# A change to a kernel

A Trainium2 kernel in raw Bass. Each change is traced through the code before it is run; then its result is given, and at the end why.

## The inputs

From the reference program:

~~~python
kernel_name = 'mk_adaln_d1_jaxref_r8_2db6c0'
_drawn_inputs = setup_inputs
def setup_inputs(seed: int=0):
    np.random.seed(seed)
    _w = jnp.asarray
    def _L0_attn_setup():
        import jax, jax.numpy as jnp
        import numpy as np
        BH = 32
        BW = 32
        key = jax.random.key(seed)
        k1, k2, k3, k4 = jax.random.split(key, 4)
        B, S, K, N = (2, 256, 512, 512)
        data = jax.random.normal(k1, (B, S, K), dtype=jnp.float32)
        weight = jax.random.normal(k2, (N, K), dtype=jnp.float32) * 0.02
        bias = jax.random.normal(k3, (N,), dtype=jnp.float32) * 0.02
        Nb, Kb = (N // BH, K // BW)
        block_on = jax.random.uniform(k4, (Nb, Kb)) < 0.3
        mask = jnp.repeat(jnp.repeat(block_on, BH, axis=0), BW, axis=1).astype(jnp.int32)
        return {'data': data, 'mask': mask, 'weight': weight, 'bias': bias}
    _L0_attn_in = _L0_attn_setup()
    def _L0_ffn_setup():
        import jax, jax.numpy as jnp
        import numpy as np
        DIM = 512
        HID = 1376
        R = 16
        SCALING = 32.0 / 16.0
        def _lora_linear(x, w, a, b):
            base = jnp.einsum('bsd,od->bso', x, w)
            low = jnp.einsum('bsr,or->bso', jnp.einsum('bsd,rd->bsr', x, a), b)
            return base + low * SCALING
        key = jax.random.key(seed)
        ks = jax.random.split(key, 10)
        s_in = 1.0 / np.sqrt(DIM)
        s_hid = 1.0 / np.sqrt(HID)
        return {'x': jax.random.normal(ks[0], (4, 256, DIM), jnp.float32), 'w1': jax.random.normal(ks[1], (HID, DIM), jnp.float32) * s_in, 'w3': jax.random.normal(ks[2], (HID, DIM), jnp.float32) * s_in, 'w2': jax.random.normal(ks[3], (DIM, HID), jnp.float32) * s_hid, 'lora_A1': jax.random.normal(ks[4], (R, DIM), jnp.float32) * s_in, 'lora_B1': jax.random.normal(ks[5], (HID, R), jnp.float32) * 0.02, 'lora_A3': jax.random.normal(ks[6], (R, DIM), jnp.float32) * s_in, 'lora_B3': jax.random.normal(ks[7], (HID, R), jnp.float32) * 0.02, 'lora_A2': jax.random.normal(ks[8], (R, HID), jnp.float32) * s_hid, 'lora_B2': jax.random.normal(ks[9], (DIM, R), jnp.float32) * 0.02}
    _L0_ffn_in = _L0_ffn_setup()
    _L0_c = _w((lambda *s: np.random.randn(*s).astype(np.float32) * 0.05)(2, 512))
    _L0_wmod = _w((lambda *s: np.random.randn(*s).astype(np.float32) * 0.05)(512, 6 * 512) * 512 ** (-0.5))
    _d = {'L0_attn_data': _L0_attn_in['data'], 'L0_attn_mask': _L0_attn_in['mask'], 'L0_attn_weight': _L0_attn_in['weight'], 'L0_attn_bias': _L0_attn_in['bias'], 'L0_ffn_w1': _L0_ffn_in['w1'], 'L0_ffn_w3': _L0_ffn_in['w3'], 'L0_ffn_w2': _L0_ffn_in['w2'], 'L0_ffn_lora_A1': _L0_ffn_in['lora_A1'], 'L0_ffn_lora_B1': _L0_ffn_in['lora_B1'], 'L0_ffn_lora_A3': _L0_ffn_in['lora_A3'], 'L0_ffn_lora_B3': _L0_ffn_in['lora_B3'], 'L0_ffn_lora_A2': _L0_ffn_in['lora_A2'], 'L0_ffn_lora_B2': _L0_ffn_in['lora_B2'], 'L0_c': _L0_c, 'L0_wmod': _L0_wmod}
    _x0 = _d['L0_attn_data']
    _d['L0_attn_data'] = jax.random.normal(jax.random.fold_in(jax.random.key(seed), 1), (2, 512, 512), dtype=_x0.dtype)
    del _x0
    return _d
def setup_inputs(seed=0):
    import zlib
    import numpy as np
    out = dict(_drawn_inputs(seed))
    spreads = {}
    factors = {'L0_attn_bias': 8.0}
    for name, (base, spread) in spreads.items():
        noise = np.random.default_rng([zlib.crc32(name.encode()), seed]).standard_normal(out[name].shape)
        drawn = base * np.exp(spread * noise) if base else spread * noise
        out[name] = jnp.asarray(drawn.astype(out[name].dtype))
    for name, factor in factors.items():
        out[name] = (out[name] * factor).astype(out[name].dtype)
    return out
~~~

## The kernel

This version passes the check below. Parts that the changes do not touch are left out, as marked.

~~~python
from contextlib import ExitStack
import numpy as np
import concourse.bass as bass
from concourse import mybir
P = 128
ALU = mybir.AluOpType
ACT = mybir.ActivationFunctionType
AX = mybir.AxisListType
F32 = mybir.dt.float32
F32R = mybir.dt.float32r
I32 = mybir.dt.int32
B, S, D, HID, R = 2, 512, 512, 1376, 16
# ... lines 13 to 16 left out
KT = D // P
T = S // P
TILES = B * T
NORMS = 2 * TILES
HT = -(-HID // P)
WIDTH = [min(P, HID - j * P) for j in range(HT)]
NB = D // BLOCK
HALF = D // 2
# ... lines 25 to 27 left out
QUAD = 32
SHIFT_A, SCALE_A, GATE_A, SHIFT_F, SCALE_F, GATE_F = range(6)
A2_COLS = -(-HT // 2) * P
# ... lines 31 to 38 left out
LORA_RAW = sum(hi - lo for lo, hi in LORA_CUTS[0:LORA_EARLY])
ROWS = 6
SELECT, UV_SELECT = 0, KT
KEEP_B = UV_SELECT + 2 * QUAD
KEEP_A, KEEP_UV, HALF_ON = KEEP_B + 1, KEEP_B + 2, KEEP_B + 3
CONST_COLS = HALF_ON + 2
# ... lines 45 to 50 stand in the diff
FIRST_MERGES = 2
def side_jobs():
# ... lines 53 to 59 stand in the diff
            jobs.append(("turn", STEP_TURN[s]))
    return jobs
SIDE_JOBS = side_jobs()
SIDE = {job: n for n, job in enumerate(SIDE_JOBS)}
def build(nc, x, x_cols, mask, weight, bias, ffn, lora, c, wmod_ca, wmod_sa, wmod, identity, blocks, consts, out):
    x_rows = x.rearrange("(b p t) d -> b p t d", b=B, p=P)
    out_rows = out.rearrange("b (p t) d -> b p t d", p=P)
    wmod_rows = wmod.rearrange("(k p) n -> p k n", p=P)
    with ExitStack() as ctx:
        def sb(name, shape, dt=F32, at=ctx):
            return at.enter_context(nc.sbuf_tensor(name, shape, dt))
        def sem(name):
            return ctx.enter_context(nc.semaphore(name))
        xt = sb("xt", [P, B, T, D])
        ht_hi = [sb(f"ht_hi{b}", [P, KT, S], F32R) for b in range(B)]
        ht_lo = [sb(f"ht_lo{b}", [P, KT, S], F32R) for b in range(B)]
# ... lines 76 to 84 left out
        shift = sb("shift", [P, KT, B])
        one_plus = sb("one_plus", [P, KT, B])
        stats = sb("stats", [P, 2, 6])
        moments = sb("moments", [P, NORMS, 2])
# ... lines 89 to 91 left out
        def weight_tiles(js, at):
            for j in js:
                up_hi.append(sb(f"w13_hi{j}", [P, KT, 2, WIDTH[j]], F32R, at))
                up_lo.append(sb(f"w13_lo{j}", [P, KT, 2, WIDTH[j]], F32R, at))
                down_hi.append(sb(f"w2_hi{j}", [P, D], F32R, at))
                down_lo.append(sb(f"w2_lo{j}", [P, D], F32R, at))
        up_hi, up_lo, down_hi, down_lo = [], [], [], []
        weight_tiles(range(1), ctx)
        with ExitStack() as early:
# ... lines 101 to 121 left out
            hbuf = sb("hbuf", [P, 2, S], at=early)
# ... lines 123 to 125 left out
        weight_tiles(range(1, HT), ctx)
        bias_sb = gate_row
        mid = [wa[:, t] for t in range(T)] + [work[:, t] for t in range(T)]
        gate_row_a = [mask_sb[:, b].bitcast(F32) for b in range(B)]
        acc = [ctx.enter_context(nc.psum_tensor(f"acc{t}", [P, D], F32)) for t in range(T)]
        up_a = ctx.enter_context(nc.psum_tensor("up_a", [P, S], F32))
        up_b = ctx.enter_context(nc.psum_tensor("up_b", [P, S], F32))
# ... lines 133 to 174 left out
        sa_ready = sem("sa_ready")
# ... lines 176 to 179 left out
        uv_ready = sem("uv_ready")
# ... lines 181 to 184 left out
        norm_rows_ready = sem("norm_rows_ready")
# ... lines 186 to 188 left out
        cols_ready = sem("cols_ready")
# ... lines 190 to 192 left out
        gates_ready = sem("gates_ready")
        gate_spread = sem("gate_spread")
        gate_copied = sem("gate_copied")
        gate_row_loaded = [[sem(f"gate_row_loaded{n}_{b}") for b in range(B)] for n in range(2)]
        stats_ready = sem("stats_ready")
        moments_ready = sem("moments_ready")
        exponent_ready = sem("exponent_ready")
        variance_ready = sem("variance_ready")
        rstd_ready = sem("rstd_ready")
        normed = sem("normed")
        turned = sem("turned")
        h_ready = sem("h_ready")
        high_ready = sem("high_ready")
        low_by_pool = sem("low_by_pool")
        low_by_dve = sem("low_by_dve")
        attn_out = sem("attn_out")
        attn_gated = sem("attn_gated")
        x1_by_pool = sem("x1_by_pool")
        x1_by_dve = sem("x1_by_dve")
# ... lines 212 to 216 left out
        h1_out = sem("h1_out")
        silu_ready = sem("silu_ready")
        h3_out = sem("h3_out")
        g_ready = sem("g_ready")
# ... lines 221 to 233 left out
        def weight_parts(r):
            j, n = divmod(r, 3)
            if n < 2:
                half = slice(n * KT // 2, (n + 1) * KT // 2)
                src = raw[:, r % SLOTS, 0:KT * WIDTH[j]].rearrange("p (k m n) -> p k m n", k=KT // 2, m=2)
                return src, up_hi[j][:, half], up_lo[j][:, half]
            return raw[0:WIDTH[j], r % SLOTS], down_hi[j][0:WIDTH[j]], down_lo[j][0:WIDTH[j]]
        def lora_place(n):
            start = sum(hi - lo for lo, hi in LORA_CUTS[n // LORA_EARLY * LORA_EARLY:n])
            return lora_raw[:, start:start + LORA_CUTS[n][1] - LORA_CUTS[n][0]]
        def turn_bank(q):
            return (up_a, up_b, side[0], side[1])[q]
        def merge_bank(r):
            return (up_b, up_a)[r] if r < FIRST_MERGES else side[SIDE[("merge", r)] % 2]
        def x1_done(i):
            by_pool = sum(m in X1_POOL for m in range(i + 1))
            return (x1_by_pool, by_pool) if i in X1_POOL else (x1_by_dve, i + 1 - by_pool)
        def x2_done(n):
            by_pool = sum(m in X2_POOL for m in range(n + 1))
            return (x2_by_pool, by_pool) if n in X2_POOL else (x2_by_dve, n + 1 - by_pool)
        def gate_bank(n):
            return side[SIDE[("gate", 1)] % 2] if n else up_b
        def moments_bank(b):
            return side[SIDE[("moments", 1)] % 2] if b else up_b
        def load_gates(queue, n, b):
            dst = gate_row if n else gate_row_a[b]
            for q in range(KT):
                row = q * QUAD + b
                queue.dma_start(dst[:, q * P:(q + 1) * P],
# ... lines 263 to 266 left out
        def _(sp):
# ... lines 268 to 297 left out
            for r in range(3 * HT):
# ... lines 299 to 301 left out
                elif r == 4:
                    sp.wait_ge(gates_ready, 1)
# ... lines 304 to 311 left out
            for b in range(B):
                sp.wait_ge(*((down_gated, T) if b else (gates_ready, 2)))
# ... lines 314 to 319 left out
        def _(pool):
# ... lines 321 to 324 left out
            for n, power in enumerate((-0.5, 0.5)):
                nc.gpsimd.memset(exponent[:, n], power).then_inc(exponent_ready, 1)
            def root(n, count, deviation=False):
                pool.wait_ge(moments_ready, n + count)
                at = slice(n, n + count)
                nc.gpsimd.tensor_scalar(rstd[:, at], moments[:, at, 1], EPS, None, ALU.add
                                        ).then_inc(variance_ready, count)
                pool.wait_ge(variance_ready, n + count)
                if deviation:
                    nc.gpsimd.tensor_tensor(moments[:, at, 1], rstd[:, at], exponent[:, 1, 0:count], ALU.pow
# ... lines 335 to 338 left out
            def x_low(k):
                pool.wait_ge(x_high_ready[1], k + 1)
                nc.gpsimd.tensor_tensor(ht_lo[1][:, k], x_chunk(1, k), f32(ht_hi[1][:, k]), ALU.subtract
                                        ).then_inc(x_low_ready[1], 1)
            def low(t):
                pool.wait_ge(high_ready, KT + t + 1)
                src = work[:, t].rearrange("p (k s) -> p k s", k=KT)
                tile = (slice(None), slice(None), slice(t * P, (t + 1) * P))
                nc.gpsimd.tensor_tensor(ht_lo[1][tile], src, f32(ht_hi[1][tile]), ALU.subtract
                                        ).then_inc(low_by_pool, 1)
            def spread(j):
                w = WIDTH[j]
                pool.wait_ge(parts_ready, 1 if j < 2 else LORA_EARLY + 1)
                pool.wait_ge(half_on_ready, 1)
                if j:
                    pool.wait_ge(merge_out, 3 * (j - 1) + 2)
                for n in range(2):
                    nc.gpsimd.tensor_scalar(b13[:, n, 0:w],
                                            f32(parts[:, LORA_B13 + j * P:LORA_B13 + j * P + w]),
                                            half_on[:, n:n + 1], None, ALU.mult).then_inc(b13_ready, 1)
            def add_x1(i):
                pool.wait_ge(attn_gated, i + 1)
                t = ORDER[i]
                nc.gpsimd.tensor_tensor(xt[:, 0, t], mid[t], xt[:, 0, t], ALU.add).then_inc(x1_by_pool, 1)
            def add_x2(n):
                b, t = divmod(n, T)
                pool.wait_ge(down_gated, n + 1)
                nc.gpsimd.tensor_tensor(xt[:, b, t], work[:, t], xt[:, b, t], ALU.add).then_inc(x2_by_pool, 1)
# ... lines 367 to 370 left out
                x_low(k)
            for i in X1_POOL:
                add_x1(i)
            spread(0)
            root(T, 2)
            root(T + 2, 2)
            root(2 * T, T, True)
            spread(1)
            spread(2)
            spread(3)
            spread(4)
            root(3 * T, 2)
            spread(5)
            root(3 * T + 2, 2)
            spread(6)
            low(0)
            spread(7)
            low(1)
            spread(8)
            low(2)
            spread(9)
            low(3)
            spread(10)
# ... lines 394 to 397 left out
        def _(act):
# ... lines 399 to 408 left out
            def ca_evacuate(n):
# ... lines 410 to 413 left out
                nc.scalar.activation(mod_rows[0:rows, 0:P], up_b[0:rows, 0:P], ACT.Copy).then_inc(ca_rows_ready, 1)
            def sa_evacuate():
                act.wait_ge(sa_out, 1)
                act.wait_ge(ca_cols_out, 2)
                nc.scalar.activation(mod_rows[:, 0:P], up_b[:, 0:P], ACT.Copy).then_inc(sa_rows_ready, 1)
            def mod_evacuate():
                act.wait_ge(mod_out, 1)
                act.wait_ge(gates_ready, 1)
                nc.scalar.activation(mod_rows[:], up_b[:, 0:HALF], ACT.Copy).then_inc(mod_rows_ready, 1)
            def x_high(b, k):
                act.wait_ge(xc_loaded[b][k], 16)
                nc.scalar.activation(ht_hi[b][:, k], x_chunk(b, k), ACT.Copy).then_inc(x_high_ready[b], 1)
            def masked_weight_high(b, k):
                act.wait_ge(wa_masked, k + 1)
                act.wait_ge(ca_ready, 2 if k else 1)
                nc.scalar.activation(wa_hi[b][:, k], wa[:, k], ACT.Identity, scale=scale_col(b, k)
                                     ).then_inc(wa_high_ready[b], 1)
            def norm_rows_evacuate(b):
                act.wait_ge(norm_rows_out, b + 1)
                at = slice(b * QUAD, b * QUAD + ROWS)
                nc.scalar.activation(norm_rows[at], moments_bank(b)[at], ACT.Copy).then_inc(norm_rows_ready, 1)
            def uv_high():
                act.wait_ge(uv_selected, 1)
                nc.scalar.activation(uv_parts[:], up_a[0:2 * QUAD], ACT.Copy).then_inc(uv_high_ready, 1)
            def gate_abs(n):
                act.wait_ge(gate_out, n + 1)
                act.wait_ge(*((cols_out, 1) if n else (sa_cols_out, 1)))
                nc.scalar.activation(mod_rows[:, 0:P], gate_bank(n)[:, 0:P], ACT.Abs, scale=2.0
                                     ).then_inc(gate_abs_ready, 1)
            def high(q):
                act.wait_ge(turned, q + 1)
                act.wait_ge(cols_ready, 1)
                act.wait_ge(attn_out, T)
# ... lines 447 to 455 stand in the diff
                act.wait_ge(turned, KT + t + 1)
                act.wait_ge(cols_ready, 1)
                src = side[SIDE[("turn", t)] % 2]
                for k in range(KT):
                    last = nc.scalar.activation(
                        work[:, t, k * P:(k + 1) * P], src[:, k * P:(k + 1) * P], ACT.Identity,
                        bias=shift[:, k, 1:2], scale=one_plus[:, k, 1:2])
                last.then_inc(h_ready, 1)
                act.wait_ge(h_ready, KT + t + 1)
                act.wait_ge(attn_out, TILES)
                nc.scalar.activation(ht_hi[1][:, :, t * P:(t + 1) * P], work[:, t].rearrange("p (k s) -> p k s", k=KT),
                                     ACT.Copy).then_inc(high_ready, 1)
            def weight_high(r):
                act.wait_ge(merged, r + 1)
                src, dst, _ = weight_parts(r)
                nc.scalar.activation(dst, src, ACT.Copy).then_inc(w_high_ready, 1)
            def lora_high(n):
                lo, hi = LORA_CUTS[n]
                act.wait_ge(lora_loaded[n], 16)
                nc.scalar.activation(parts[:, lo:hi], lora_place(n), ACT.Copy).then_inc(parts_high_ready, 1)
# ... lines 476 to 488 left out
            masked_weight_high(1, 3)
            x_high(1, 0)
            sa_evacuate()
# ... lines 492 to 514 stand in the diff
            for n in range(LORA_EARLY, len(LORA_CUTS)):
                lora_high(n)
            for s in range(B * HT):
                w = WIDTH[s % HT]
                more = s + 1 < HT
                act.wait_ge(h1_out, s + 1)
# ... lines 521 to 528 stand in the diff
                act.wait_ge(g_ready, s + 1)
                nc.scalar.activation(g_hi[s % 2][0:w], g[0:w], ACT.Copy).then_inc(g_high_ready, 1)
                if more:
# ... lines 532 to 537 stand in the diff
        def _(dve):
            nc.vector.memset(f32(g_hi[0][:]), 1.0).then_inc(warm_ready, 1)
            def moment(n, src):
                if n >= 2:
# ... lines 542 to 544 left out
                nc.vector.bn_aggr(moments[:, n], stats[:, n % 2]).then_inc(moments_ready, 1)
            def moment_a(b, t):
                dve.wait_ge(x_loaded[b][t], 16)
                moment(NORM_A[b] + t, xt[:, b, t])
            def norm(n, b, t):
                dve.wait_ge(rstd_ready, n + 1)
                nc.vector.tensor_scalar(work[:, t], xt[:, b, t], moments[:, n, 0:1], rstd[:, n:n + 1],
                                        ALU.subtract, ALU.mult).then_inc(normed, 1)
            def norm_parts(b):
                dve.wait_ge(deviation_ready, b + 1)
                at = slice(NORM_A[b], NORM_A[b] + T)
                dve.wait_ge(norm_cols_cleared, 1)
                cols = norm_cols[:, :, b * QUAD:b * QUAD + ROWS].rearrange("p t (v c) -> p t v c", v=2)
                nc.vector.tensor_copy(cols[:, :, :, 0:2], moments[:, at].unsqueeze(3).broadcast_to([P, T, 2, 2])
                                      ).then_inc(norm_high_ready, 1)
                dve.wait_ge(norm_high_ready, b + 1)
                nc.vector.tensor_tensor(cols[:, :, :, 2], moments[:, at], f32(cols[:, :, :, 0]), ALU.subtract
                                        ).then_inc(norm_cols_ready, 1)
            def low(q):
                dve.wait_ge(high_ready, q + 1)
# ... lines 565 to 570 stand in the diff
                                        ).then_inc(x_low_ready[0], 1)
            def columns_ca(n):
                dve.wait_ge(uv_cols_cleared, 1)
                dve.wait_ge(ca_cols_out, n + 1)
                src = up_b[:, 2 * P:3 * P].rearrange("p (k r) -> p k r", k=KT)[:, 1:KT, 0:B] if n else up_b[:, P:P + B]
                scales = uv_cols[:, :, 0:2 * B].rearrange("p k (b v) -> p k b v", v=2)[:, :, :, 0]
                nc.vector.tensor_scalar(scales[:, 1:KT] if n else scales[:, 0], src, 1.0, None, ALU.add
                                        ).then_inc(ca_ready, 1)
            def columns_sa():
                dve.wait_ge(sa_cols_out, 1)
                shifts = uv_cols[:, :, 0:2 * B].rearrange("p k (b v) -> p k b v", v=2)[:, :, :, 1]
                nc.vector.tensor_copy(shifts, up_b[:, P:2 * P].rearrange("p (k r) -> p k r", k=KT)[:, :, 0:B]
                                      ).then_inc(sa_ready, 1)
            def columns_f():
                dve.wait_ge(cols_out, 1)
                src = up_b[:, 0:HALF].rearrange("p (c v h b) -> p v h c b", c=2, v=2, h=2)
                nc.vector.tensor_copy(shift[:].rearrange("p (h c) b -> p h c b", h=2), src[:, 0, :, :, 0:B])
                nc.vector.tensor_scalar(one_plus[:].rearrange("p (h c) b -> p h c b", h=2), src[:, 1, :, :, 0:B],
                                        1.0, None, ALU.add).then_inc(cols_ready, 1)
            def mask_sum(k):
                dve.wait_ge(mask_loaded[k], 16)
                nc.vector.tensor_reduce(mask_part[:, k * NB:(k + 1) * NB],
                                        mask_sb[:, k].rearrange("p (n c) -> p n c", c=BLOCK),
                                        AX.X, ALU.add).then_inc(mask_summed, 1)
            def mask_weight(k):
                blocks = slice(k * NB, (k + 1) * NB)
                dve.wait_ge(mask_out, k + 1)
                nc.vector.tensor_scalar(block_on[:, blocks], up_a[:, blocks], 0.0, None, ALU.is_gt
# ... lines 599 to 602 left out
                nc.vector.tensor_tensor(tile, tile, block_on[:, blocks].unsqueeze(2).broadcast_to([P, NB, BLOCK]),
                                        ALU.mult).then_inc(wa_masked, 1)
            def masked_weight_low(b, k):
                dve.wait_ge(wa_high_ready[b], k + 1)
                nc.vector.scalar_tensor_tensor(wa_lo[b][:, k], wa[:, k], scale_col(b, k), f32(wa_hi[b][:, k]),
                                               ALU.mult, ALU.subtract).then_inc(wa_low_ready[b], 1)
            def uv_sum():
                dve.wait_ge(uv_out, 1)
                dve.wait_ge(bias_loaded, 16 * B)
                nc.vector.tensor_tensor(uv_rows[:], up_a[:], bias_sb[:], ALU.add).then_inc(uv_rows_ready, 1)
            def uv_split():
                dve.wait_ge(uv_high_ready, 1)
                dve.wait_ge(const_loaded, 16)
                nc.vector.scalar_tensor_tensor(uv_parts[:], f32(uv_parts[:]), const[0:2 * QUAD, KEEP_UV:KEEP_UV + 1],
                                               up_a[0:2 * QUAD], ALU.mult, ALU.add).then_inc(uv_ready, 1)
            def gates_of(n):
                dst = (gates_a, gates_f)[n]
                dve.wait_ge(gate_abs_ready, n + 1)
                nc.vector.tensor_scalar(dst[:], gate_bank(n)[:, 0:P], 0.0, -0.5, ALU.is_ge, ALU.add
                                        ).then_inc(gate_sign_ready, 1)
                dve.wait_ge(gate_sign_ready, n + 1)
                nc.vector.scalar_tensor_tensor(dst[:], mod_rows[:, 0:P], 2 * GATE_MIN, dst[:], ALU.max, ALU.mult
                                               ).then_inc(gates_ready, 1)
            def lora_part(n):
                lo, hi = LORA_CUTS[n]
                keep = KEEP_A if n in LORA_A else KEEP_B
                dve.wait_ge(parts_high_ready, n + 1)
                nc.vector.scalar_tensor_tensor(parts[:, lo:hi], f32(parts[:, lo:hi]), const[:, keep:keep + 1],
                                               lora_place(n), ALU.mult, ALU.add).then_inc(parts_ready, 1)
            def attn_gate(b, i):
                t = ORDER[i]
                dve.wait_ge(attn_out, b * T + i + 1)
                dve.wait_ge(rstd_ready, NORM_A[b] + T)
                if b:
                    dve.wait_ge(gate_row_loaded[0][b], 16 * KT)
                    dve.wait_ge(turned, KT)
                else:
                    dve.wait_ge(gate_copied, 1)
                n = NORM_A[b] + t
                nc.vector.scalar_tensor_tensor(mid[b * T + t], attn[b][t][:], rstd[:, n:n + 1], gate_row_a[b],
                                               ALU.mult, ALU.mult).then_inc(attn_gated, 1)
            def add_x1(b, i):
                t = ORDER[i]
                dve.wait_ge(attn_gated, b * T + i + 1)
                nc.vector.tensor_tensor(xt[:, b, t], mid[b * T + t], xt[:, b, t], ALU.add).then_inc(x1_by_dve, 1)
            def merge(r):
                src, _, _ = weight_parts(r)
                rows = WIDTH[r // 3] if r % 3 == 2 else P
                cols = D if r % 3 == 2 else KT * WIDTH[r // 3]
# ... lines 652 to 654 left out
                nc.vector.scalar_tensor_tensor(w, merge_bank(r)[0:rows, 0:cols], SCALING, w,
                                               ALU.mult, ALU.add).then_inc(merged, 1)
            def weight_low(r):
                src, high, low_part = weight_parts(r)
                dve.wait_ge(w_high_ready, r + 1)
                nc.vector.tensor_tensor(low_part, src, f32(high), ALU.subtract).then_inc(w_ready, 1)
            def down_end(n):
                b, t = divmod(n, T)
# ... lines 663 to 666 left out
                nc.vector.tensor_tensor(work[:, t], acc[t][:], gate_row[:], ALU.mult).then_inc(down_gated, 1)
# ... lines 668 to 670 left out
                nc.vector.tensor_tensor(xt[:, b, t], work[:, t], xt[:, b, t], ALU.add).then_inc(x2_by_dve, 1)
# ... lines 672 to 690 left out
            for t in range(T):
                moment_a(0, t)
            masked_weight_low(1, 1)
            norm_parts(0)
# ... lines 695 to 711 stand in the diff
                if i == 1:
                    columns_f()
            merge(0)
            for i in range(2):
                norm(NORM_F[0] + i, 0, ORDER[i])
            merge(1)
            for i in range(2, T):
                norm(NORM_F[0] + i, 0, ORDER[i])
# ... lines 720 to 734 stand in the diff
                more = s + 1 < HT
                if s + 1 <= HT:
                    weight_low(3 * (s + 1) - 1)
                if more:
                    merge(3 * (s + 1))
                    merge(3 * (s + 1) + 1)
                    weight_low(3 * (s + 1))
# ... lines 742 to 747 stand in the diff
                if more:
                    merge(3 * (s + 1) + 2)
                dve.wait_ge(g_high_ready, s + 1)
# ... lines 751 to 758 stand in the diff
                    for i in range(T):
                        add_x1(1, i)
                elif s in (2, 3):
                    for t in (2 * s - 4, 2 * s - 3):
                        dve.wait_ge(x1_by_dve, T - len(X1_POOL) + ORDER.index(t) + 1)
# ... lines 764 to 767 left out
                if s == HT:
# ... lines 769 to 771 left out
                down_end(n)
        @block.tensor
        def _(pe):
            def free_side(job):
                n = SIDE[job]
                if n < 2:
                    pe.wait_ge(h_ready, KT - 1 + n)
                else:
                    kind, index = SIDE_JOBS[n - 2]
                    if kind == "moments":
                        pe.wait_ge(norm_rows_ready, 2)
                    elif kind == "gate":
                        pe.wait_ge(gates_ready, 2)
                    elif kind == "turn":
                        pe.wait_ge(h_ready, KT + index + 1)
                    else:
                        pe.wait_ge(merged, index + 1)
                return side[n % 2]
            def turn(q):
                pe.wait_ge(normed, T)
                if q == 0:
                    pe.wait_ge(merged, FIRST_MERGES)
                elif q == 2:
                    pe.wait_ge(attn_gated, T)
                dst = turn_bank(q)
                for t in range(T):
                    last = nc.tensor.transpose(dst[:, t * P:(t + 1) * P], work[:, t, q * P:(q + 1) * P], ident[:])
                last.then_inc(turned, 1)
            def turn_tile(t):
                dst = free_side(("turn", t))
                pe.wait_ge(normed, T + t + 1)
                for k in range(KT):
                    last = nc.tensor.transpose(dst[:, k * P:(k + 1) * P], work[:, t, k * P:(k + 1) * P], ident[:])
                last.then_inc(turned, 1)
            def rows_ca(n):
                pe.wait_ge(ca_loaded[n], 16)
                for k in range(KT):
                    for q in range(1, KT) if n else (0,):
                        last = nc.tensor.matmul(up_b[q * QUAD:(q + 1) * QUAD, 0:P], silu_c[:, k], ca_sb[:, q, k],
                                                start=(k == 0), stop=(k == KT - 1))
                last.then_inc(ca_out, 1)
            def columns_ca(n):
                pe.wait_ge(ca_rows_ready, n + 1)
                rows = P if n else QUAD
                nc.tensor.transpose(up_b[:, (n + 1) * P:(n + 1) * P + rows], mod_rows[0:rows, 0:P],
                                    ident[0:rows, 0:rows]).then_inc(ca_cols_out, 1)
            def rows_sa():
                pe.wait_ge(sa_loaded, 16)
                pe.wait_ge(ca_ready, 2)
                for k in range(KT):
                    for q in range(KT):
                        last = nc.tensor.matmul(up_b[q * QUAD:(q + 1) * QUAD, 0:P], silu_c[:, k],
                                                sa_sb[:, k, q * P:(q + 1) * P], start=(k == 0), stop=(k == KT - 1))
                last.then_inc(sa_out, 1)
            def columns_sa():
                pe.wait_ge(sa_rows_ready, 1)
                nc.tensor.transpose(up_b[:, P:2 * P], mod_rows[:, 0:P], ident[:]).then_inc(sa_cols_out, 1)
            def uv():
                pe.wait_ge(sa_ready, 1)
                pe.wait_ge(block_on_ready, KT)
                pe.wait_ge(wa_masked, KT)
                for k in range(KT):
                    last = nc.tensor.matmul(up_a[k * QUAD:(k + 1) * QUAD], uv_cols[:, k], wa[:, k],
                                            start=True, stop=True)
                last.then_inc(uv_out, 1)
            def uv_select():
                pe.wait_ge(uv_rows_ready, 1)
                pe.wait_ge(const_loaded, 16)
                nc.tensor.matmul(up_a[0:2 * QUAD], const[:, UV_SELECT:UV_SELECT + 2 * QUAD], uv_rows[:],
# ... lines 841 to 846 stand in the diff
                                               f32(norm_cols[:, t, 0:b * QUAD + ROWS]), ident[:])
# ... lines 848 to 854 stand in the diff
                        last = nc.tensor.matmul(up_b[q * QUAD:(q + 1) * QUAD, 0:HALF], silu_c[:, k],
                                                wmod_sb[:, k, at:at + HALF], start=(k == 0), stop=(k == KT - 1))
                last.then_inc(mod_out, 1)
            def columns_f():
                pe.wait_ge(mod_rows_ready, 1)
                for c in range(2):
                    last = nc.tensor.transpose(up_b[:, c * P:(c + 1) * P], mod_rows[:, c * P:(c + 1) * P], ident[:])
                last.then_inc(cols_out, 1)
            def gate_rows(n):
                at = ((GATE_F if n else GATE_A) - GATE_A) * D
                dst = free_side(("gate", 1)) if n else up_b
                if n:
# ... lines 867 to 873 stand in the diff
                                                wmod_sb[:, k, at + q * P:at + (q + 1) * P],
                                                start=(k == 0), stop=(k == KT - 1))
# ... lines 876 to 884 stand in the diff
            def mask_blocks(k):
                blocks = slice(k * NB, (k + 1) * NB)
                pe.wait_ge(mask_summed, k + 1)
                if k:
                    pe.wait_ge(block_on_ready, k)
                nc.tensor.matmul(up_a[:, blocks], block_ones[:], mask_part[:, blocks],
                                 start=True, stop=True).then_inc(mask_out, 1)
            def attend(b, k, m, tiles):
# ... lines 893 to 895 left out
                elif m == 1:
# ... lines 897 to 899 left out
                h, w = ((ht_hi, wa_hi), (ht_hi, wa_lo), (ht_lo, wa_hi))[m]
                for t in tiles:
                    if b and k == 0 and m == 0 and t in ORDER[0:2]:
                        pe.wait_ge(attn_gated, ORDER.index(t) + 1)
                    nc.tensor.matmul(attn[b][t][:], h[b][:, k, t * P:(t + 1) * P], w[b][:, k],
                                     start=(k == 0 and m == 0), stop=False)
            def attend_end(b):
                pe.wait_ge(norm_rows_ready, b + 1)
                pe.wait_ge(uv_ready, 1)
                rows = slice(b * QUAD, b * QUAD + ROWS)
                for t in ORDER:
                    nc.tensor.matmul(attn[b][t][:], norm_rows[rows, t * P:(t + 1) * P], uv_parts[rows],
                                     start=False, stop=True).then_inc(attn_out, 1)
            def merge(r):
                j, n = divmod(r, 3)
                w = WIDTH[j]
# ... lines 916 to 922 stand in the diff
                if n < 2:
                    pe.wait_ge(b13_ready, 2 * (j + 1))
                    for k in range(KT // 2):
                        at = LORA_A13 + (n * KT // 2 + k) * P
                        last = nc.tensor.matmul(dst[:, k * 2 * w:(k + 1) * 2 * w], parts[:, at:at + P],
                                                b13[:, :, 0:w], start=True, stop=True)
                else:
                    if j == 2:
                        pe.wait_ge(parts_ready, len(LORA_CUTS))
# ... lines 932 to 952 stand in the diff
                pe.wait_ge(g_low_ready, s + 1)
                pe.wait_ge(w_ready, 3 * j + 3)
                if j == 0:
# ... lines 956 to 959 left out
                last = nc.tensor.matmul(acc[t][:], lo, down_hi[j][0:w], start=False, stop=(j == HT - 1))
                if j == HT - 1:
                    last.then_inc(down_out, 1)
# ... lines 963 to 993 left out
            attend(1, 0, 1, first)
            columns_sa()
            attend(1, 1, 0, first)
# ... lines 997 to 1011 stand in the diff
            for m in range(3):
                attend(1, 0, m, last_two)
            mod_rows_f()
# ... lines 1015 to 1024 left out
            for q in range(KT):
                turn(q)
            for s in range(B * HT):
                more = s + 1 < HT
                if s == HT:
# ... lines 1030 to 1048 stand in the diff
                    if t == 1 and more:
                        merge(3 * (s + 1) + 2)
                if s in STEP_TURN:
                    turn_tile(STEP_TURN[s])
            for t in range(T):
                down(B * HT - 1, t)
def launch_inputs(x, mask, weight, bias, w1, w3, w2, a1, b1, a3, b3, a2, b2, c, wmod):
    def by_feature(m):
        return m.reshape(KT, P, -1).transpose(1, 0, 2)
    ffn = np.zeros((3 * HT, P, D), np.float32)
    for j, w in enumerate(WIDTH):
        both = np.stack([by_feature(up[j * P:j * P + w].T) for up in (w1, w3)], axis=2)
# ... lines 1061 to 1065 left out
    for n, (a, b) in enumerate(((a1, b1), (a3, b3))):
# ... lines 1067 to 1070 left out
    for j, w in enumerate(WIDTH):
# ... lines 1072 to 1120 left out
~~~

## The check

Each version is built for the chip and then run in the instruction-level simulator with its race detector on. The run must end, and the outputs must be finite and agree with the reference within bounds. A version can fail by a data race, a semaphore race, a deadlock, NaN or inf, wrong values, a read of memory that it has not written, or a refusal by the build. The simulator fills memory that was never written with NaN and refuses most reads of bytes that still belong to an earlier tile.

## Change 1, to the kernel above

~~~diff
--- before.py
+++ after.py
@@ -45,6 +45,7 @@
 ORDER = (2, 3, 0, 1)
 NORM_A, NORM_F = (0, 2 * T), (T, 3 * T)
 X1_POOL = (0, 1)
+WHOLE_DVE = (0, 1)
 X2_POOL = (0, 1, 2, T, T + 2)
 STEP_TURN = {4: 0, 5: 1, 6: 2, 7: 3}
 MERGES = [("merge", r) for r in range(3 * HT)]
@@ -53,7 +54,7 @@
     jobs = [MERGES[2]]
     for s in range(HT):
         if s == 0:
-            jobs += [("moments", 1)] + MERGES[3:5] + [("gate", 1), MERGES[5]]
+            jobs += MERGES[3:5] + [("gate", 1), ("moments", 1), MERGES[5]]
         else:
             jobs += MERGES[3 * (s + 1):3 * (s + 2)]
         if s in STEP_TURN:
@@ -447,9 +448,7 @@
                 nc.scalar.activation(ht_hi[0][:, q], turn_bank(q)[:], ACT.Identity, bias=shift[:, q, 0:1],
                                      scale=one_plus[:, q, 0:1]).then_inc(high_ready, 1)
             def whole(q):
-                act.wait_ge(high_ready, q + 1)
-                if q >= 2:
-                    act.wait_ge(low_by_dve, q - 1)
+                act.wait_ge(low_by_dve, q - 1)
                 nc.scalar.activation(hbuf[:, q % 2], turn_bank(q)[:], ACT.Identity, bias=shift[:, q, 0:1],
                                      scale=one_plus[:, q, 0:1]).then_inc(h_ready, 1)
             def modulate_tile(t):
@@ -492,23 +491,19 @@
             x_high(1, 1)
             x_high(1, 2)
             x_high(1, 3)
+            gate_abs(0)
             norm_rows_evacuate(0)
-            gate_abs(0)
             uv_high()
+            act.wait_ge(gate_spread, 1)
+            nc.scalar.activation(gate_row_a[0], up_b[:], ACT.Copy).then_inc(gate_copied, 1)
             lora_high(0)
-            act.wait_ge(gate_spread, 1)
-            nc.scalar.activation(gate_row_a[0], up_a[:], ACT.Copy).then_inc(gate_copied, 1)
             lora_high(1)
             mod_evacuate()
             weight_high(0)
             lora_high(2)
             weight_high(1)
-            high(0)
-            high(1)
-            whole(0)
-            high(2)
-            high(3)
-            whole(1)
+            for q in range(KT):
+                high(q)
             whole(2)
             whole(3)
             weight_high(2)
@@ -521,8 +516,6 @@
                 if s:
                     act.wait_ge(g_low_ready, s)
                 nc.scalar.activation(g[0:w], up_a[0:w], ACT.Silu).then_inc(silu_ready, 1)
-                if s == 0:
-                    norm_rows_evacuate(1)
                 if more:
                     weight_high(3 * (s + 1))
                     weight_high(3 * (s + 1) + 1)
@@ -532,6 +525,7 @@
                     weight_high(3 * (s + 1) + 2)
                 if s == 0:
                     gate_abs(1)
+                    norm_rows_evacuate(1)
                 if s in STEP_TURN:
                     modulate_tile(STEP_TURN[s])
         @block.vector
@@ -565,6 +559,11 @@
                 dve.wait_ge(h_ready, q + 1)
                 nc.vector.tensor_tensor(ht_lo[0][:, q], hbuf[:, q % 2], f32(ht_hi[0][:, q]), ALU.subtract
                                         ).then_inc(low_by_dve, 1)
+            def whole(q):
+                dve.wait_ge(turned, q + 1)
+                dve.wait_ge(cols_ready, 1)
+                nc.vector.tensor_scalar(hbuf[:, q % 2], turn_bank(q)[:], one_plus[:, q, 0:1], shift[:, q, 0:1],
+                                        ALU.mult, ALU.add).then_inc(h_ready, 1)
             def x_low(k):
                 dve.wait_ge(x_high_ready[0], k + 1)
                 nc.vector.tensor_tensor(ht_lo[0][:, k], x_chunk(0, k), f32(ht_hi[0][:, k]), ALU.subtract
@@ -695,17 +694,17 @@
             columns_sa()
             masked_weight_low(1, 2)
             uv_sum()
+            gates_of(0)
             masked_weight_low(1, 3)
-            gates_of(0)
             uv_split()
             nc.vector.tensor_copy(half_on[:], const[:, HALF_ON:HALF_ON + 2]).then_inc(half_on_ready, 1)
-            lora_part(0)
             for i in range(T):
                 attn_gate(0, i)
-            lora_part(1)
             for i in range(T):
                 if i not in X1_POOL:
                     add_x1(0, i)
+            lora_part(0)
+            lora_part(1)
             for i in range(T):
                 dve.wait_ge(*x1_done(i))
                 moment(NORM_F[0] + i, xt[:, 0, ORDER[i]])
@@ -720,15 +719,10 @@
             weight_low(0)
             weight_low(1)
             lora_part(2)
-            moment_a(1, 0)
-            low(0)
-            moment_a(1, 1)
-            low(1)
-            moment_a(1, 2)
-            low(2)
-            moment_a(1, 3)
-            low(3)
-            norm_parts(1)
+            whole(0)
+            whole(1)
+            for q in range(KT):
+                low(q)
             merge(2)
             for s in range(B * HT):
                 w = WIDTH[s % HT]
@@ -742,6 +736,12 @@
                     weight_low(3 * (s + 1) + 1)
                 if s == 0:
                     lora_part(LORA_EARLY)
+                    for t in range(T):
+                        moment_a(1, t)
+                    norm_parts(1)
+                elif s == 1:
+                    for i in range(T):
+                        attn_gate(1, i)
                 dve.wait_ge(silu_ready, s + 1)
                 dve.wait_ge(h3_out, s + 1)
                 nc.vector.tensor_tensor(g[0:w], up_b[0:w], g[0:w], ALU.mult).then_inc(g_ready, 1)
@@ -751,8 +751,6 @@
                 nc.vector.tensor_tensor(g_lo[s % 2][0:w], g[0:w], f32(g_hi[s % 2][0:w]),
                                         ALU.subtract).then_inc(g_low_ready, 1)
                 if s == 0:
-                    for i in range(T):
-                        attn_gate(1, i)
                     gates_of(1)
                     lora_part(LORA_EARLY + 1)
                 elif s == 1:
@@ -841,6 +839,8 @@
                                  start=True, stop=True).then_inc(uv_selected, 1)
             def turn_moments(b):
                 pe.wait_ge(norm_cols_ready, b + 1)
+                if not b:
+                    pe.wait_ge(gates_ready, 1)
                 dst = free_side(("moments", 1)) if b else up_b
                 for t in range(T):
                     last = nc.tensor.transpose(dst[0:b * QUAD + ROWS, t * P:(t + 1) * P],
@@ -848,7 +848,7 @@
                 last.then_inc(norm_rows_out, 1)
             def mod_rows_f():
                 pe.wait_ge(wmod_f_loaded, 16)
-                pe.wait_ge(gates_ready, 1)
+                pe.wait_ge(gate_copied, 1)
                 for k in range(KT):
                     for q in range(4):
                         at = ((SHIFT_F, SCALE_F)[q // 2] - GATE_A) * D + q % 2 * HALF
@@ -867,7 +867,7 @@
                     pe.wait_ge(wmod_gf_loaded, 16)
                 else:
                     pe.wait_ge(wmod_ga_loaded, 16)
-                    pe.wait_ge(norm_rows_ready, 1)
+                    pe.wait_ge(sa_ready, 1)
                 for k in range(KT):
                     for q in range(KT):
                         last = nc.tensor.matmul(dst[q * QUAD:(q + 1) * QUAD, 0:P], silu_c[:, k],
@@ -876,9 +876,9 @@
                 last.then_inc(gate_out, 1)
             def spread_gate():
                 pe.wait_ge(gates_ready, 1)
-                pe.wait_ge(uv_ready, 1)
+                pe.wait_ge(norm_rows_ready, 1)
                 for q in range(KT):
-                    last = nc.tensor.matmul(up_a[:, q * P:(q + 1) * P],
+                    last = nc.tensor.matmul(up_b[:, q * P:(q + 1) * P],
                                             const[:, SELECT + q:SELECT + q + 1].broadcast_to([P, P]),
                                             gates_a[:], start=True, stop=True)
                 last.then_inc(gate_spread, 1)
@@ -916,7 +916,7 @@
                 if r == 0:
                     pe.wait_ge(cols_ready, 1)
                 elif r == 1:
-                    pe.wait_ge(gate_copied, 1)
+                    pe.wait_ge(uv_ready, 1)
                 else:
                     free_side(("merge", r))
                 dst = merge_bank(r)
@@ -932,21 +932,30 @@
                     at, b2 = LORA_A2 + (j // 2) * P, LORA_B2 + j % 2 * D
                     last = nc.tensor.matmul(dst[0:w], parts[:, at:at + w], parts[:, b2:b2 + D], start=True, stop=True)
                 last.then_inc(merge_out, 1)
-            def up(s, n, dst, signal):
+            def up_high(s, n, dst):
                 b, j = divmod(s, HT)
                 w = WIDTH[j]
                 pe.wait_ge(w_high_ready, 3 * j + 2)
-                for m, (w_part, h) in enumerate([(up_hi, ht_hi), (up_lo, ht_hi), (up_hi, ht_lo)]):
+                for m, w_part in enumerate((up_hi, up_lo)):
                     if m == 1:
                         pe.wait_ge(w_ready, 3 * j + 2)
                     for k in range(KT):
                         if s == 0 and m == 0:
                             pe.wait_ge(high_ready, k + 1)
-                        elif s == 0 and m == 2:
-                            pe.wait_ge(low_by_dve, k + 1)
-                        last = nc.tensor.matmul(dst[0:w], w_part[j][:, k, n], h[b][:, k],
-                                                start=(m == 0 and k == 0), stop=(m == 2 and k == KT - 1))
+                        nc.tensor.matmul(dst[0:w], w_part[j][:, k, n], ht_hi[b][:, k],
+                                         start=(m == 0 and k == 0), stop=False)
+            def up_rest(s, n, dst, signal):
+                b, j = divmod(s, HT)
+                w = WIDTH[j]
+                for k in range(KT):
+                    if s == 0:
+                        pe.wait_ge(low_by_dve, k + 1)
+                    last = nc.tensor.matmul(dst[0:w], up_hi[j][:, k, n], ht_lo[b][:, k],
+                                            start=False, stop=(k == KT - 1))
                 last.then_inc(signal, 1)
+            def up(s, n, dst, signal):
+                up_high(s, n, dst)
+                up_rest(s, n, dst, signal)
             def down(s, t):
                 b, j = divmod(s, HT)
                 w = WIDTH[j]
@@ -997,15 +1006,15 @@
             attend(1, 1, 1, first)
             uv()
             attend(1, 0, 2, first)
-            turn_moments(0)
+            gate_rows(0)
             attend(1, 2, 0, first)
             uv_select()
+            turn_moments(0)
             attend(1, 1, 2, first)
-            gate_rows(0)
             attend(1, 2, 1, first)
+            spread_gate()
             attend(1, 3, 0, first)
             attend_end(0)
-            spread_gate()
             attend(1, 3, 1, first)
             attend(1, 2, 2, first)
             attend(1, 3, 2, first)
@@ -1030,19 +1039,27 @@
                     pe.wait_ge(high_ready, KT + T)
                     pe.wait_ge(low_by_pool, T)
                 pe.wait_ge(*((silu_ready, s) if s else (h_ready, 1)))
-                up(s, 0, up_a, h1_out)
-                if s == 0:
+                if s:
+                    up(s, 0, up_a, h1_out)
+                else:
+                    up_high(0, 0, up_a)
+                    pe.wait_ge(h_ready, 2)
+                    up_high(0, 1, up_b)
+                    up_rest(0, 0, up_a, h1_out)
                     pe.wait_ge(parts_ready, LORA_EARLY)
                     merge(2)
-                    turn_moments(1)
+                if s == 1:
+                    attend_end(1)
                 if more:
                     merge(3 * (s + 1))
                     merge(3 * (s + 1) + 1)
-                pe.wait_ge(*((g_ready, s) if s else (h_ready, 2)))
-                up(s, 1, up_b, h3_out)
-                if s == 0:
-                    attend_end(1)
+                if s:
+                    pe.wait_ge(g_ready, s)
+                    up(s, 1, up_b, h3_out)
+                else:
+                    up_rest(0, 1, up_b, h3_out)
                     gate_rows(1)
+                    turn_moments(1)
                 for t in range(T):
                     if s:
                         down(s - 1, t)
~~~

### Trace

1. The hunks in order.
 - Constants: adds `WHOLE_DVE`, which no printed line reads.
 - `side_jobs`: the s=0 list becomes merges 3 and 4, gate, moments, merge 5. This shifts `SIDE` numbers and side banks.
 - ACT `whole`: only the `low_by_dve` wait stays (`q - 1`).
 - ACT prologue: `gate_abs(0)` moves earlier, the gate copy reads `up_b`, four `high` calls come first, and only `whole(2)` and `whole(3)` stay.
 - ACT s=0: `norm_rows_evacuate(1)` moves behind `gate_abs(1)`.
 - DVE: new `whole(q)` writes `hbuf`, reads `turn_bank(q)` and increments `h_ready`.
 - DVE prologue: `gates_of(0)` is earlier, `lora_part(0)` and `lora_part(1)` are later. `moment_a(1, *)` and `norm_parts(1)` go to s=0, and `attn_gate(1, *)` goes to s=1.
 - PE: `turn_moments(0)` gains a `gates_ready` wait, `mod_rows_f` waits for `gate_copied`, and `gate_rows(0)` waits for `sa_ready`. `spread_gate` uses `up_b`, and `merge(1)` waits for `uv_ready`.
 - PE: `up` is split into `up_high` and `up_rest`. Prologue calls are reordered, `attend_end(1)` moves to s=1, and `turn_moments(1)` follows `gate_rows(1)`.

2. `up_b` in the prologue. `gate_rows(0)` waits for `sa_ready` 1, so DVE has read the shift columns. `gate_abs(0)` and `gates_of(0)` read it, then `turn_moments(0)` waits for `gates_ready` 1. `norm_rows_evacuate(0)` reads it, and `spread_gate` waits for `norm_rows_ready` 1. The copy reads it, and `mod_rows_f` waits for `gate_copied` 1. Each rewrite follows the last reader.

3. `up_a` after `uv_select`. `uv_high` and `uv_split` read it. `merge(1)` writes it after `pe.wait_ge(uv_ready, 1)`, which is the later of those two reads. `uv_split` waits for `uv_high_ready` first. This bank is covered.

4. `hbuf` slots. DVE writes slot 0 and slot 1, then `low(0)` waits for `high_ready` 1 and `h_ready` 1. ACT `whole(2)` waits for `low_by_dve` 1 before it overwrites slot 0, and `whole(3)` waits for 2. Can ACT's increment stand in for DVE's second? `low(0)` sits behind `whole(1)` on the DVE queue, strict FIFO, so by then `h_ready` is 2. ACT gives 3 and 4. The counts hold.

5. `whole(0)` on DVE waits for `turned` 1 and `cols_ready` 1 and reads `up_a`. ACT `high(0)` waits for `turned` 1, `cols_ready` 1 and `attn_out` 4, and reads the same bank. Does anything order the two reads? `weight_low(1)` only shows that ACT finished `weight_high(1)`, the instruction before `high(0)`. Nothing orders `high(0)` and `whole(0)`, and the same holds for q=1. The Trainium skill's PSUM page says a ScalarE read and a VectorE read of one bank and quadrant at the same time do collide. This stays open: the bytes do not conflict, but the banks may.

6. The up split at s=0. `up_high(0, 0, up_a)` needs `h_ready` 1 and `high_ready` 1, so both readers of `up_a` are done. `up_high(0, 1, up_b)` comes after `h_ready` 2 and `high_ready` 4. Each bank gets one start at k=0 of m=0, and `up_rest` has the stop. The two groups lie in different banks, so their bits are separate.

7. New side numbering: merge 2 is 0, merge 3 is 1, merge 4 is 2, gate is 3, moments is 4, merge 5 is 5, merge 6 is 6. PE issues merge 2, merge 3, merge 4, `gate_rows(1)`, `turn_moments(1)`, then merge 5 at t == 1, so the order agrees. Banks are n % 2.

8. `free_side` waits for these. n=0 needs `h_ready` 3 and n=1 needs 4, from ACT `whole(2)` and `whole(3)`. n=2 looks at job 0 and needs `merged` 3. n=3 (gate) looks at job 1, merge 3, and needs `merged` 4. n=4 (moments) looks at job 2 and needs `merged` 5. n=5 (merge 5) looks at `SIDE_JOBS[3]`, which is now the gate, so PE runs `pe.wait_ge(gates_ready, 2)`. Before the change job 3 was merge 4, and merge 5 needed only `merged` 5.

9. Who brings `gates_ready` to 2? `gates_of(1)` on DVE, by its last `then_inc(gates_ready, 1)`. At s=0 DVE runs merge 3, merge 4, the low parts, `lora_part(LORA_EARLY)`, `moment_a`, `norm_parts(1)` and the g product. Then comes `if more: merge(3 * (s + 1) + 2)`, which is merge 5. After that come the `g_high_ready` wait and `g_lo`, and only then `gates_of(1)`.

10. DVE `merge(5)` reads `merge_bank(5)`, which PE's `merge(5)` fills. The lines before that read are left out, but it must be held for PE's `merge_out`. So DVE merge 5 needs PE merge 5, PE merge 5 needs `gates_ready` 2, and that needs DVE past merge 5. This is a cycle.

11. Could ACT break it? `gates_of(1)` also needs `gate_abs_ready` 2. At s=0 ACT calls `weight_high(3 * (s + 1) + 2)`, that is `weight_high(5)`, with `act.wait_ge(merged, r + 1)` at 6, before `gate_abs(1)`. `merged` 6 comes from DVE merge 5. ACT is held in the same ring, now by printed lines: `gate_abs(1)` needs `merged` 6, and `gates_ready` 2 needs `gate_abs(1)`.

12. The values at the stop: `merged` 5, `merge_out` 5, `gates_ready` 1, `gate_abs_ready` 1. PE's `gate_rows(1)` and `turn_moments(1)` can be issued, since `merged` 4 and 5 are reached. No other engine has a printed increment of `gates_ready`, and Pool's `spread(2)` only needs `merge_out` 5.

13. The rest, briefly. `attend_end(1)` at s=1 precedes `attn_gate(1, *)` on DVE at s=1, and it needs `norm_rows_ready` 2 from ACT's late call at s=0. That order would work if s=0 ended. DVE's `norm_parts(1)` needs Pool's root of `2 * T`, which waits on `moment_a(1, *)` just before it.

14. Weighing. The stall at merge 5 happens on every schedule. The two-engine read of `up_a` and `up_b` comes earlier, but it conflicts only if bank reads alone count as a conflict and the two overlap. The forecast is a deadlock in step s=0, with PE waiting for `gates_ready` 2, DVE in merge 5 and ACT waiting for `merged` 6. A bank conflict is the second possibility.

Verdict before the run: it deadlocks (chance of passing: 4 in 100).

### Result

The version failed with a data race.

~~~text
PsumBankConflict: PSUM bank conflict (core 0): DVE READ(up_a) and the earlier Activation READ(up_a) both use PSUM bank 4, partitions 0-31, and nothing orders them: the earlier instruction is Activation instruction #37 and engine DVE is only synchronized with Activation instructions through #36.
Prior Instruction I-392 : ACT Activation wait:S[attn_out]>=4 out=[dt.float32r@ht_hi0_set:[[2048, 128], [1, 512]]] in=[dt.float32@up_a_set:[[512, 128], [1, 512]], dt.float32@shift_set:[[8, 128], [1, 1]], dt.float32@one_plus_set:[[8, 128], [1, 1]], 0] func=ActivationFunctionType.Identity  update:S[high_ready]++1
Current Instruction I-791 : DVE TensorScalarPtr wait:S[cols_ready]>=1 out=[dt.float32@hbuf_set:[[1024, 128], [1, 512]]] in=[dt.float32@up_a_set:[[512, 128], [1, 512]], dt.float32@one_plus_set:[[8, 128], [1, 1]], dt.float32@shift_set:[[8, 128], [1, 1]]] op0=AluOpType.mult reverse0=False op1=AluOpType.add reverse1=False apply_transpose=False is_tensor_scalar_addr=False is_scalar_tensor_tensor=False is_tensor_tensor_scan=False negate_second_output=False  update:S[h_ready]++1
~~~

## Trying a fix

Step 5 found it: I-392 is `high(0)`, I-791 `whole(0)`, bank 4 `up_a`; #36 precedes #37. `whole` must wait for `high_ready`. Steps 8 to 11's ring needs gates before merge 5. Pool's root awaits `moments_ready` 12 before `spread(1)`, which merge 3 needs: another ring.

~~~diff
--- before.py
+++ after.py
@@ -376,6 +376,6 @@
             root(T, 2)
             root(T + 2, 2)
+            spread(1)
             root(2 * T, T, True)
-            spread(1)
             spread(2)
             spread(3)
@@ -522,8 +522,9 @@
                 act.wait_ge(g_ready, s + 1)
                 nc.scalar.activation(g_hi[s % 2][0:w], g[0:w], ACT.Copy).then_inc(g_high_ready, 1)
+                if s == 0:
+                    gate_abs(1)
                 if more:
                     weight_high(3 * (s + 1) + 2)
                 if s == 0:
-                    gate_abs(1)
                     norm_rows_evacuate(1)
                 if s in STEP_TURN:
@@ -562,4 +563,5 @@
             def whole(q):
                 dve.wait_ge(turned, q + 1)
+                dve.wait_ge(high_ready, q + 1)
                 dve.wait_ge(cols_ready, 1)
                 nc.vector.tensor_scalar(hbuf[:, q % 2], turn_bank(q)[:], one_plus[:, q, 0:1], shift[:, q, 0:1],
@@ -746,4 +748,6 @@
                 dve.wait_ge(h3_out, s + 1)
                 nc.vector.tensor_tensor(g[0:w], up_b[0:w], g[0:w], ALU.mult).then_inc(g_ready, 1)
+                if s == 0:
+                    gates_of(1)
                 if more:
                     merge(3 * (s + 1) + 2)
@@ -752,5 +756,4 @@
                                         ALU.subtract).then_inc(g_low_ready, 1)
                 if s == 0:
-                    gates_of(1)
                     lora_part(LORA_EARLY + 1)
                 elif s == 1:
~~~

`high_ready` 1 and 2 order both pairs of bank reads. `gates_ready` 2 now comes before merge 5 on DVE and ACT, and `spread(1)` no longer needs the moments that DVE takes after merges 3 and 4. The remaining risk is memory: `attn_gate(1, *)` and the late `norm_rows` write may touch early buffers that later weight tiles reuse, and that layout is left out. A pass is somewhat likelier than not. Chance of passing: 64 in 100.

The patched version passed the check.

The check passed, so the patched version no longer has the bank conflict and has no deadlock; it was not run on a chip. The added `high_ready` wait cures the fault and gives up only the freedom of DVE `whole(q)` to run before ACT `high(q)` ends. Its `turned` wait is now redundant. The gate and Pool hunks were not run alone. Both rings rest on DVE `merge` waiting for `merge_out` in left-out lines, so neither is proven.

## Why change 1 failed

The rule comes from the message and the Trainium skill's PSUM page: two engines on one bank and quadrant must be ordered, reads against reads included. The checker demands the order and no observed overlap. Before the change both readers were on ACT, so the rule for two engines did not apply to them.

A run on a chip can go wrong when the reads overlap: that page measured ScalarE and VectorE reads of one bank raising `PSUM_COLLISION`, with wrong data mostly returned.

The trace in hindsight. Step 5 found the exact pair and the missing order, but left the fault open, although the page it cited counts reads against reads. Step 14 then ranked the pair below the stall as needing overlap, though the check needs only a missing order and the reads stand in the prologue.

The merge 5 ring of steps 8 to 11 follows from the code if the unprinted lines of DVE `merge` wait for `merge_out`; no run showed it. The patched version lacks it: `gate_abs(1)` and `gates_of(1)` now precede the work on merge 5 in their queues.

Steps 12 and 13 missed an earlier ring under the same assumption. PE `merge(3)` needs `b13_ready` 4 from `spread(1)`. In the failing version Pool runs `root(2 * T, T, True)` first, and the last four of the 12 increments it awaits come from `moment_a(1, t)`, behind DVE `merge(3)`. So `merged` would stop at 3, not 5, and the stop at merge 5 that step 14 forecast for every schedule would not be reached. The patched version puts `spread(1)` before that root. Step 12 is also wrong that `spread(2)` only needs `merge_out` 5: its printed lines also wait for `half_on_ready` 1 and `parts_ready` at `LORA_EARLY + 1`.

To carry over. When a read or write of a PSUM bank moves to another engine, look for the semaphore waits that order it against each access by another engine to the same bank and quadrant, and count a missing order as a fault even if both are reads. When work moves later on one queue, recheck every other queue whose earlier items wait for it.
